# A change to a kernel

A Trainium2 kernel in raw Bass. Each change is traced through the code before it is run; then its result is given, and at the end why.

## The inputs

From the reference program:

~~~python
kernel_name = 'mk_adaln_d1_jaxref_r4_f00bca'
_drawn_inputs = setup_inputs
def setup_inputs(seed: int=0):
    np.random.seed(seed)
    _w = jnp.asarray
    def _L0_attn_setup():
        import jax, jax.numpy as jnp
        import numpy as np
        EPS = 1e-08
        def _combine(c1, c2):
            a1, b1 = c1
            a2, b2 = c2
            return (a1 * a2, a2 * b1 + b2)
        key = jax.random.key(seed)
        ks = jax.random.split(key, 5)
        B, S, D = (4, 512, 256)
        H = 2 * D
        x = jax.random.normal(ks[0], (B, S, D), dtype=jnp.float32)
        rms_scale = jnp.ones((D,), dtype=jnp.float32)
        split_scale = jax.random.uniform(ks[1], (D,), dtype=jnp.float32)
        W_K = jax.random.normal(ks[2], (D, H), dtype=jnp.float32) * D ** (-0.5)
        W_ugg = jax.random.normal(ks[3], (D, 3 * H), dtype=jnp.float32) * D ** (-0.5)
        W_out = jax.random.normal(ks[4], (H, D), dtype=jnp.float32) * H ** (-0.5)
        return {'x': x, 'rms_scale': rms_scale, 'split_scale': split_scale, 'W_K': W_K, 'W_ugg': W_ugg, 'W_out': W_out}
    _L0_attn_in = _L0_attn_setup()
    def _L0_ffn_setup():
        import jax, jax.numpy as jnp
        import numpy as np
        N_EMBED = 256
        FFN_HIDDEN = 1024
        NUM_EXPERTS = 8
        TOP_K = 2
        key = jax.random.key(seed)
        ks = jax.random.split(key, 8)
        d, f, E = (N_EMBED, FFN_HIDDEN, NUM_EXPERTS)
        s_d = 1.0 / np.sqrt(d)
        s_f = 1.0 / np.sqrt(f)
        return {'x': jax.random.normal(ks[0], (2, 512, d), dtype=jnp.float32), 'Wg': jax.random.uniform(ks[1], (d, E), jnp.float32, -s_d, s_d), 'bg': jax.random.uniform(ks[2], (E,), jnp.float32, -s_d, s_d), 'W1': jax.random.uniform(ks[3], (E, d, f), jnp.float32, -s_d, s_d), 'b1': jax.random.uniform(ks[4], (E, f), jnp.float32, -s_d, s_d), 'W2': jax.random.uniform(ks[5], (E, f, d), jnp.float32, -s_f, s_f), 'b2': jax.random.uniform(ks[6], (E, d), jnp.float32, -s_f, s_f)}
    _L0_ffn_in = _L0_ffn_setup()
    _L0_c = _w((lambda *s: np.random.randn(*s).astype(np.float32) * 0.05)(4, 256))
    _L0_wmod = _w((lambda *s: np.random.randn(*s).astype(np.float32) * 0.05)(256, 6 * 256) * 256 ** (-0.5))
    _d = {'L0_attn_x': _L0_attn_in['x'], 'L0_attn_rms_scale': _L0_attn_in['rms_scale'], 'L0_attn_split_scale': _L0_attn_in['split_scale'], 'L0_attn_W_K': _L0_attn_in['W_K'], 'L0_attn_W_ugg': _L0_attn_in['W_ugg'], 'L0_attn_W_out': _L0_attn_in['W_out'], 'L0_ffn_Wg': _L0_ffn_in['Wg'], 'L0_ffn_bg': _L0_ffn_in['bg'], 'L0_ffn_W1': _L0_ffn_in['W1'], 'L0_ffn_b1': _L0_ffn_in['b1'], 'L0_ffn_W2': _L0_ffn_in['W2'], 'L0_ffn_b2': _L0_ffn_in['b2'], 'L0_c': _L0_c, 'L0_wmod': _L0_wmod}
    _x0 = _d['L0_attn_x']
    _d['L0_attn_x'] = jax.random.normal(jax.random.fold_in(jax.random.key(seed), 1), (4, 1024, 256), dtype=_x0.dtype)
    del _x0
    return _d
def setup_inputs(seed=0):
    import zlib
    import numpy as np
    out = dict(_drawn_inputs(seed))
    spreads = {'L0_attn_rms_scale': (1.0, 0.6)}
    factors = {'L0_attn_split_scale': 4.433,
     'L0_attn_W_K': 8.0,
     'L0_ffn_bg': 8.0,
     'L0_ffn_b1': 25.42,
     'L0_ffn_b2': 8.0}
    for name, (base, spread) in spreads.items():
        noise = np.random.default_rng([zlib.crc32(name.encode()), seed]).standard_normal(out[name].shape)
        drawn = base * np.exp(spread * noise) if base else spread * noise
        out[name] = jnp.asarray(drawn.astype(out[name].dtype))
    for name, factor in factors.items():
        out[name] = (out[name] * factor).astype(out[name].dtype)
    return out
~~~

## The kernel

This version passes the check below. Parts that the changes do not touch are left out, as marked.

~~~python
from contextlib import ExitStack
import concourse.bass as bass
# ... lines 3 to 8 stand in the diff
AX = mybir.AxisListType.X
D = 256
H = 512
E = 8
FF = 1024
NF = FF // 128
T = 512
TE = 256
MW = 8
DW = D + MW
NG = 8
NB = 4
TOK = NG * T
CAP = TOK
MAGIC = 0x5F3759DF
def build(nc, x, rms, split, W_K, W_ugg, W_out, Wg, bg, W1, b1, W2, b2, c, wmod, out):
# ... lines 25 to 31 left out
    with ExitStack() as ctx:
        def sem(name):
            return ctx.enter_context(nc.semaphore(name))
        def sb(stack, name, shape, dt=F32):
            return stack.enter_context(nc.sbuf_tensor(name, shape, dt))
        h2all = sb(ctx, "h2all", [128, 4 * NG, DW])
        wraw0 = sb(ctx, "wraw", [128, 4096])
# ... lines 39 to 46 stand in the diff
        sv = sb(ctx, "sv", [128, 2])
        sgc = sb(ctx, "sgc", [128, 8])
        scT = sb(ctx, "scT", [128, 2, NB])
        wg = sb(ctx, "wg", [128, 2, E])
# ... lines 51 to 60 left out
        Lg = sb(ctx, "Lg", [128, 4, E])
        mx1 = sb(ctx, "mx1", [128, 4])
        mx2 = sb(ctx, "mx2", [128, 4])
# ... lines 64 to 71 stand in the diff
        wsum = sb(ctx, "wsum", [128, 2, 4])
        prem = sb(ctx, "prem", [128, 2, MW])
        prex = sb(ctx, "prex", [128, 4, 2, E])
        prei = sb(ctx, "prei", [128, 2, E], I32)
        nf = sb(ctx, "nf", [128, E])
        ncmp = sb(ctx, "ncmp", [128, E, 14])
        kf = sb(ctx, "kf", [128, E])
        kint = sb(ctx, "kint", [128, E], I32)
        nmint = sb(ctx, "nmint", [128, E], I32)
        tp = [ctx.enter_context(nc.psum_tensor(f"tp{i}", [128, 512], F32)) for i in range(2)]
        mm = [ctx.enter_context(nc.psum_tensor(f"mm{i}", [128, 512], F32)) for i in range(4)]
        yb = [ctx.enter_context(nc.psum_tensor(f"yb{i}", [128, 512], F32)) for i in range(2)]
        with ExitStack() as p1:
# ... lines 85 to 98 left out
            cy = sb(p1, "cy", [128, 4])
            og = sb(p1, "og", [128, 2, T])
            oh = sb(p1, "oh", [128, 3, T], F32R)
            ol = sb(p1, "ol", [128, 3, T], F32R)
            h2T = sb(p1, "h2T", [128, 2, T])
        with ExitStack() as p2:
            SH = [None, None]
# ... lines 106 to 131 left out
        wraw = [wraw0[:, :], h2f[:, 0:4096]]
        wat = wraw[0].rearrange("p (c n) -> p c n", c=2)
        em8 = iof[:, 0:32].rearrange("p (j e) -> p j e", j=4)
        ebase = iof[:, 32:64].rearrange("p (j e) -> p j e", j=4)
        thr = iof[:, 64:176].rearrange("p (e m) -> p e m", e=E)
        tq = iof[:, 176:178]
        nom0 = iof[:, 178:180]
        dump = iof[:, 180:196].rearrange("p (j e) -> p j e", j=2)
# ... lines 140 to 147 stand in the diff
        def w(eng, name, n):
            if n > 0:
                eng.wait_ge(S[name], n)
        def bc(ap, j):
            return ap.unsqueeze(1).to_broadcast([128, j, ap.shape[-1]])
        steps = []
        def step(engine):
            def add(fn):
                steps.append((engine, fn))
                return fn
            return add
# ... lines 159 to 163 left out
        def lk(eng, ins, name="ch"):
            count[name] += 1
            n = count[name]
            ins.then_inc(S[name], 1)
            yield
            eng.wait_ge(S[name], n)
# ... lines 170 to 177 left out
        def mod(b, n):
            return mb[:, b % 3, n * D:(n + 1) * D]
# ... lines 180 to 198 left out
        def setup():
            @step("sp")
            def _(e):
# ... lines 202 to 212 left out
                e.dma_start(wg[:, :, :], Wg.rearrange("(c p) n -> p c n", p=128)).then_inc(S["gat"], 16)
# ... lines 214 to 224 left out
                for n in range(E):
                    e.dma_start(Xd[n * CAP:n * CAP + 128, :], zfill).then_inc(S["zf"], 16)
# ... lines 227 to 229 left out
            def _(e):
                e.memset(ident[:, :], 0.0).then_inc(S["cst"], 1)
                e.memset(upper[:, :], 1.0).then_inc(S["cst"], 1)
                e.memset(ones[:, :], 1.0).then_inc(S["cst"], 1)
# ... lines 234 to 239 left out
                e.memset(csum[:, :], 0.0).then_inc(S["cst"], 1)
# ... lines 241 to 251 left out
                e.memset(prem[:, :, :], 0.0).then_inc(S["met"], 1)
                w(e, "met", 1)
                e.memset(prem[:, :, 2:4], -1.0).then_inc(S["met"], 1)
                e.iota(prem[:, :, 4].bitcast(I32), [[128, 2]], base=0, channel_multiplier=1).then_inc(S["met"], 1)
                e.iota(prem[:, :, 5].bitcast(I32), [[0, 2]], base=5, channel_multiplier=0).then_inc(S["met"], 1)
            @step("pe")
            def _(e):
                w(e, "cst", 6)
                w(e, "vec", 64)
                e.transpose(tp[0][:, 0:76], vrow[:, :], ident[0:76, 0:76]).then_inc(S["vT"], 1)
# ... lines 262 to 266 left out
                i.then_inc(S["mod"], 1)
                for n in range(3):
# ... lines 269 to 271 left out
                    i.then_inc(S["mod"], 1)
            @step("act")
            def _(e):
                w(e, "vTc", 1)
                e.activation(sgc[:, :], vT[:, 68:76], ACT.Sigmoid).then_inc(S["sgc"], 1)
            @step("dve")
            def _(e):
                w(e, "vT", 1)
                e.tensor_copy(vT[:, :], tp[0][:, 0:76]).then_inc(S["vTc"], 1)
# ... lines 281 to 288 left out
        def weights_hi(k):
            @step("act")
            def _(e):
                w(e, "wa", 32)
                w(e, "sv", 1)
                e.activation(WH[:, k, :], wat[:, k, :], ACT.Copy, scale=sv[:, k:k + 1]).then_inc(S["wh"], 1)
        def weights_lo(k):
            @step("dve")
            def _(e):
                w(e, "wh", k + 1)
                e.scalar_tensor_tensor(WL[:, k, :], wat[:, k, :], sv[:, k:k + 1], WH[:, k, :].bitcast(F32),
                                       ALU.mult, ALU.subtract).then_inc(S["wl"], 1)
        def weights_out():
            @step("act")
            def _(e):
                w(e, "wo", 16)
                e.activation(WOH[:, :, :], wo_raw, ACT.Copy).then_inc(S["woh"], 1)
            @step("dve")
            def _(e):
                w(e, "woh", 1)
                e.tensor_tensor(WOL[:, :, :], wo_raw, WOH[:, :, :].bitcast(F32), ALU.subtract).then_inc(S["wol"], 1)
        def mod_first():
            @step("dve")
            def _(e):
                w(e, "mod", 1)
                e.tensor_copy(mb[:, 0, 0:D], mm[3][:, 0:D])
                e.tensor_scalar(mb[:, 0, D:2 * D], mm[3][:, D:2 * D], 1.0, None, ALU.add).then_inc(S["md"], 1)
        def mod_rows():
            @step("act")
            def _(e):
                for n in range(3):
                    w(e, "mod", n + 2)
                    e.activation(modr[:, n * 512:(n + 1) * 512], mm[n][0:NB, :], ACT.Copy).then_inc(S["modc"], 1)
# ... lines 322 to 332 left out
            def _(e):
                w(e, "modc", 3)
                one(e)(1)
                one(e)(4)
                weave(guard(e, 2, mtmp[:, 0, :], "ch"), guard(e, 5, mtmp[:, 1, :], "ch2"))
                e.sem_inc(S["modr"], 1)
        def token_columns():
            @step("pool")
            def _(e):
# ... lines 342 to 344 left out
                e.memset(h2all[:, :, D + 6:D + 8], 0.0).then_inc(S["met"], 1)
                e.iota(h2all[:, :, D + 4].bitcast(I32), [[128, 4 * NG]], base=0, channel_multiplier=1)\
                    .then_inc(S["met"], 1)
                e.iota(h2all[:, :, D + 5].rearrange("p (b t) -> p b t", b=NB).bitcast(I32), [[6, NB], [0, 8]], base=5,
                       channel_multiplier=0).then_inc(S["met"], 1)
        def load_expert(e, n):
            raw = wraw[n % 2]
            e.dma_start(raw[:, 0:2048].rearrange("p (c n) -> p c n", c=2),
                        W1[n].rearrange("(c p) n -> p c n", p=128)).then_inc(S[f"raw{n % 2}"], 16)
            e.dma_start(raw[:, 2048:4096].rearrange("p (c n) -> p c n", c=NF),
                        W2[n].rearrange("(c p) n -> p c n", p=128)).then_inc(S[f"raw{n % 2}"], 16)
# ... lines 356 to 363 left out
            def _(e):
                w(e, "s1", g + 1)
                w(e, "t1", g - 2)
                for j in range(4):
                    i = e.activation(hb[:, g % 3, j, :], xb[:, g % 3, j, :], ACT.Identity,
                                     scale=rsn[:, g % 2, 0, j:j + 1], bias=rsn[:, g % 2, 1, j:j + 1])
                i.then_inc(S["z"], 1)
# ... lines 371 to 383 left out
            def _(e):
                w(e, "h", g + 1)
                w(e, "xt", 2 * g)
                w(e, "r", g - 1)
                for j in range(4):
                    i = e.activation(xnb[:, j, :], hb[:, g % 3, j, :], ACT.Square,
                                     accum_out=ss[:, g % 2, j:j + 1])
                i.then_inc(S["sq"], 1)
# ... lines 392 to 402 left out
            def _(e):
                w(e, "r", g + 1)
                for j in range(4):
                    i = e.activation(xnb[:, j, :], hb[:, g % 3, j, :], ACT.Copy, scale=rin[:, g % 2, j:j + 1])
                i.then_inc(S["xn"], 1)
        def xt(g):
# ... lines 409 to 420 left out
            def _(e):
                for k in range(2):
                    w(e, "xt", 2 * g + k + 1)
                    if g >= 2:
                        w(e, "mm", 16 * (g - 1))
                    e.activation(xh[:, g % 2, k, :], tp[k][:, :], ACT.Copy).then_inc(S["xh"], 1)
            @step("dve")
            def _(e):
                for k in range(2):
                    w(e, "xh", 2 * g + k + 1)
                    e.tensor_tensor(xl[:, g % 2, k, :], tp[k][:, :], xh[:, g % 2, k, :].bitcast(F32), ALU.subtract)\
                        .then_inc(S["xl"], 1)
        KINDS = (("sg", 2), ("u", 1), ("k", 0), ("so", 3))
        def main(g, hc, between=None):
            n = 4 * g + hc
            for part in range(2):
                @step("pe")
                def _(e, part=part):
# ... lines 439 to 443 left out
                    for q in range(2 * part, 2 * part + 2):
# ... lines 445 to 452 left out
                        i.then_inc(S["mm"], 1)
# ... lines 454 to 456 left out
            def _(e):
                w(e, "mm", 4 * n + 1)
                w(e, "u", n - 1)
                e.activation(sgi[:, n % 2, :], mm[0][:, :], ACT.Sigmoid).then_inc(S["sg"], 1)
# ... lines 461 to 464 left out
                e.activation(kb[:, hc, 1:T + 1], mm[2][:, :], ACT.Sigmoid).then_inc(S["k"], 1)
                w(e, "mm", 4 * n + 4)
                w(e, "og", n - 1)
                e.activation(sgo[:, n % 2, :], mm[3][:, :], ACT.Sigmoid).then_inc(S["so"], 1)
            @step("dve")
            def _(e):
                w(e, "mm", 4 * n + 2)
                w(e, "sg", n + 1)
                e.tensor_tensor(ub[:, :], mm[1][:, :], sgi[:, n % 2, :], ALU.mult).then_inc(S["u"], 1)
# ... lines 474 to 478 left out
                e.tensor_tensor_scan(ob[:, :], kb[:, hc, 0:T], ub[:, :],
                                     cy[:, hc:hc + 1] if g % 2 else 0.0, ALU.mult, ALU.add).then_inc(S["sc"], 1)
                w(e, "sc", n + 1)
                if g % 2 == 0:
                    link(e, e.tensor_copy(cy[:, hc:hc + 1], ob[:, T - 1:T]))
            @step("dve")
            def _(e):
                w(e, "so", n + 1)
                w(e, "ol", n - 1)
                e.tensor_tensor(og[:, n % 2, :], ob[:, :], sgo[:, n % 2, :], ALU.mult).then_inc(S["og"], 1)
        def split_o(g, hc):
            n = 4 * g + hc
            @step("act")
            def _(e):
# ... lines 493 to 508 stand in the diff
                for j in range(4):
                    o = yb[j // 2][:, (j % 2) * D:(j % 2 + 1) * D]
                    for t, (a, b) in enumerate(((oh, WOH), (oh, WOL), (ol, WOH))):
                        i = e.matmul(o, a[:, n % 3, j * 128:(j + 1) * 128], b[:, hc, :],
                                     start=(hc == 0 and j % 2 == 0 and t == 0), stop=(hc == 3 and t == 2),
                                     skip_group_check=True)
                i.then_inc(S["y"], 1)
        def post(g):
            b = g // 2
            @step("dve")
            def _(e):
# ... lines 520 to 526 left out
                i.then_inc(S["t1"], 1)
            @step("pool" if g < NG - 1 else "dve")
            def _(e):
                w(e, f"mb{b % 3}", 16 * (b // 3 + 1))
                w(e, "t1", g + 1)
                e.tensor_tensor(x2b[:, g % 2, :, :], x2b[:, g % 2, :, :], bc(mod(b, 2), 4), ALU.mult)\
                    .then_inc(S["bas"], 1)
        def add_x(g):
            @step("dve")
            def _(e):
                w(e, "bas", g + 1)
                e.tensor_tensor(x2b[:, g % 2, :, :], x2b[:, g % 2, :, :], xb[:, g % 3, :, :], ALU.add)\
                    .then_inc(S["x2"], 1)
            @step("sp")
            def _(e):
                w(e, "x2", g + 1)
                e.dma_start(rows(out_rows, g), x2b[:, g % 2, :, :]).then_inc(S[f"x2w{g % 2}"], 16)
                if g + 3 < NG:
                    e.dma_start(xb[:, g % 3, :, :], rows(x_rows, g + 3)).then_inc(S[XS[g % 3]], 16)
        def ln2_stats(e, g):
            w(e, "x2", g + 1)
            i = yield from moments(e, x2b[:, g % 2, :, :], 1, rsn2[:, g % 2, :, :], ("z2", g - 1))
            i.then_inc(S["s2"], 1)
        def ln2_h(g):
            b = g // 2
            @step("act")
            def _(e):
                w(e, "s2", g + 1)
                w(e, "wol", 1)
                w(e, "zf", 16 * E)
                for j in range(4):
                    i = e.activation(h2all[:, 4 * g + j, 0:D], x2b[:, g % 2, j, :], ACT.Identity,
                                     scale=rsn2[:, g % 2, 0, j:j + 1], bias=rsn2[:, g % 2, 1, j:j + 1])
                i.then_inc(S["z2"], 1)
            last = g == NG - 1
            @step("dve" if last else "pool")
            def _(e):
# ... lines 564 to 570 stand in the diff
                    w(e, "h2", g + 1)
                    e.dma_start(mb[:, 0, :], modd[3, :].partition_broadcast(128)).then_inc(S["mb0"], 16)
# ... lines 573 to 581 stand in the diff
                                        h2all[:, 4 * g + j, k * 128:(k + 1) * 128], ident[:, :])
                    i.then_inc(S["ht"], 1)
            @step("act")
            def _(e):
                w(e, "lg", g)
# ... lines 587 to 600 stand in the diff
            w(e, "lg", g + 1)
            m1, m2 = mx1[:, :], mx2[:, :]
# ... lines 603 to 605 left out
            def first(src, mx, to):
                yield from lk(e, e.tensor_tensor(rt[:, 0, :, :], src, wide(mx), ALU.is_equal), "ch2")
# ... lines 608 to 614 stand in the diff
            yield from lk(e, e.scalar_tensor_tensor(rt[:, 1, :, :], sel1, -3e38, Lg[:, :, :], ALU.mult, ALU.add), "ch2")
            yield from lk(e, e.tensor_reduce(m2, rt[:, 1, :, :], AX, ALU.max), "ch2")
            yield from first(rt[:, 1, :, :], m2, sel2)
            e.tensor_tensor(selb[:, :, :], sel1, sel2, ALU.add).then_inc(S["m"], 1)
            yield
            w(e, "cw", g)
            e.tensor_tensor(exw[:, :, 0:E], Lg[:, :, :], wide(m1), ALU.subtract)
            yield
            e.tensor_tensor(exw[:, :, E], m2, m1, ALU.subtract).then_inc(S["e1"], 1)
        def sigm(g):
            @step("act")
            def _(e):
                w(e, "e1", g + 1)
                w(e, "cw", g)
                e.activation(sgw[:, :, :], exw[:, :, :], ACT.Sigmoid).then_inc(S["e2"], 1)
        def cweights(e, g):
            hm = h2all[:, 4 * g:4 * g + 4, :]
            w(e, "e2", g + 1)
            yield from lk(e, e.tensor_scalar(exw[:, :, :], sgw[:, :, :], -1.0, 1.0, ALU.mult, ALU.add), "ch3")
            yield from lk(e, e.reciprocal(exw[:, :, :], exw[:, :, :]), "ch3")
            yield from lk(e, e.tensor_tensor(exw[:, :, :], sgw[:, :, :], exw[:, :, :], ALU.mult), "ch3")
            yield from lk(e, e.tensor_reduce(wsum[:, 0, :], exw[:, :, 0:E], AX, ALU.add), "ch3")
            yield from lk(e, e.scalar_tensor_tensor(wsum[:, 1, :], wsum[:, 0, :], 1e-8, exw[:, :, E],
                                                    ALU.mult, ALU.add), "ch3")
            yield from lk(e, e.tensor_scalar(wsum[:, 1, :], wsum[:, 1, :], 1.0, None, ALU.add), "ch3")
            yield from lk(e, e.reciprocal(hm[:, :, D], wsum[:, 1, :]), "ch3")
            e.tensor_tensor(hm[:, :, D + 1], exw[:, :, E], hm[:, :, D], ALU.mult).then_inc(S["cw"], 1)
        def rank(g):
# ... lines 643 to 661 stand in the diff
            yield from lk(e, e.tensor_tensor(rt[:, 3, :, :], rt[:, 2, :, :], sel1, ALU.mult), "ch2")
            hm = h2all[:, 4 * g:4 * g + 4, :]
            w(e, "met", 7)
            yield from lk(e, e.tensor_reduce(hm[:, :, D + 2], rt[:, 3, :, :], AX, ALU.add), "ch2")
            yield from lk(e, e.tensor_tensor(rt[:, 3, :, :], rt[:, 2, :, :], sel2, ALU.mult), "ch2")
# ... lines 667 to 674 stand in the diff
                def wide(v):
                    return v.unsqueeze(2).to_broadcast([128, 2, E])
                x, v = prex[:, 2, :, :], prex[:, 3, :, :]
                link(e, e.tensor_tensor(x, rt[:, 2, 0:2, :], wide(tq), ALU.subtract))
                link(e, e.tensor_tensor(v, x, ebase[:, 0:2, :], ALU.is_ge))
                link(e, e.scalar_tensor_tensor(v, selb[:, 0:2, :], 0.5, v, ALU.is_lt, ALU.mult))
        def empties_where():
            @step("dve")
            def _(e):
# ... lines 684 to 691 left out
                e.tensor_scalar(prei[:, :, :], t, float(DW // MW), float(D // MW), ALU.mult, ALU.add)\
                    .then_inc(S["prei"], 1)
        def empties_put(e, n):
            for j in range(2):
                e.indirect_dma_start(out=Xm, out_offset=bass.IndirectOffsetOnAxis(ap=prei[:, j, n:n + 1], axis=0),
                                     in_=prem[:, j, :], in_offset=None).then_inc(S["pre1" if n else "pre0"], 16)
        def scatter(g, half):
            @step("pool")
            def _(e):
                w(e, "pos", g + 1)
                w(e, "cw", g + 1)
                w(e, "zf", 16 * E)
                for j in range(4 * g + 2 * half, 4 * g + 2 * half + 2):
                    for p in (pos[:, 0, :], pos[:, 1, :]):
# ... lines 706 to 721 stand in the diff
                link(e, e.tensor_reduce(kf[:, :], ncmp[:, :, :], AX, ALU.add))
                e.tensor_scalar(kint[:, :], kf[:, :], 1.0, None, ALU.add).then_inc(S["kr"], 1)
# ... lines 724 to 739 stand in the diff
        def counter(e, engine, names):
            rl = {k: e.alloc_register(f"{engine}_{k}") for k in names}
# ... lines 742 to 749 left out
        def pe_experts(e):
            rl, due = counter(e, "pe", ("g", "hlo", "yev", "xin", "fl"))
            def turn():
                due("xin", 32)
                for k in range(2):
                    for j in range(2):
                        i = e.transpose(tp[k][:, j * 128:(j + 1) * 128], xin[:, j, k * 128:(k + 1) * 128],
                                        ident[:, :])
                    i.then_inc(S["tp2"], 1)
# ... lines 759 to 770 stand in the diff
                        for t, (a, b) in enumerate(((w1h, fh), (w1h, fl), (w1l, fh))):
                            i = e.matmul(mm[f % 4][:, 0:TE], a[:, k, f * 128:(f + 1) * 128], b[:, k, :],
                                         start=(k == 0 and t == 0), stop=(k == 1 and t == 2))
                    i.then_inc(S["l1"], 1)
                def layer2(f):
# ... lines 776 to 778 left out
                    for j in range(2):
                        for t, (a, b) in enumerate(((hh, w2h), (hh, w2l), (hl, w2h))):
                            i = e.matmul(yb[0][:, j * D:(j + 1) * D], a[:, f, j * 128:(j + 1) * 128], b[:, f, :],
                                         start=(f == 0 and j == 0 and t == 0), stop=(f == NF - 1 and t == 2),
                                         skip_group_check=True)
                    i.then_inc(S["l2"], 1)
                def tile(first):
                    due("fl", 2)
                    for f in range(NF):
                        layer1(f)
                        if f >= 4:
                            layer2(f - 4)
                    layer2(NF - 4)
# ... lines 792 to 798 stand in the diff
                for k in range(2):
                    due("tp2", 1)
                    e.activation(fh[:, k, :], tp[k][:, 0:TE], ACT.Copy).then_inc(S["fh"], 1)
# ... lines 802 to 807 stand in the diff
                def tile(first):
                    for f in range(NF):
                        due("l1", 1)
                        due("hlo", 1)
                        due("l2", 1)
                        bias = b1T[:, n * NF + f:n * NF + f + 1]
# ... lines 814 to 821 stand in the diff
            e.reg_mov(rl["l2"], NF)
            e.reg_mov(rl["ch3"], count["ch3"])
            def own(ins):
                ins.then_inc(S["ch3"], 1)
            def part():
                for k in range(2):
                    due("fh", 1)
                    e.tensor_tensor(fl[:, k, :], tp[k][:, 0:TE], fh[:, k, :].bitcast(F32), ALU.subtract)\
                        .then_inc(S["fl"], 1)
                due("xin", 32)
# ... lines 832 to 837 stand in the diff
                    w(e, "b2", 16)
                def high(f):
# ... lines 840 to 842 left out
                def tile(first):
                    a, b, c_ = (wsl[:, q, :, :] for q in range(3))
                    place = xm[:, :, 2:4]
                    small = {
# ... lines 847 to 851 left out
                        5: lambda: e.tensor_scalar(nom[:, :], nom[:, :], float(TE), None, ALU.add),
                    }
                    if first:
                        own(e.tensor_scalar(nom[:, :], nom0, float(n * CAP), None, ALU.add))
                        due("ch3", 1)
                    for f in range(NF):
                        high(f)
                        if f in small:
                            if f > 1:
# ... lines 861 to 871 stand in the diff
                    due("ch3", 1)
                    due("gg", 32)
                    part()
                    due("l2", NF)
                    own(e.tensor_tensor(ysb[:, :, :], yb[0][:, :].rearrange("p (j d) -> p j d", j=2),
                                        bc(b2b[:, n, :], 2), ALU.add))
                    due("ch3", 1)
                    for j in range(2):
# ... lines 880 to 886 stand in the diff
            def load(rows_of):
                due("tp2", 2)
                due("ma", 1)
# ... lines 890 to 904 stand in the diff
                e.reg_mov(r_pos, 0)
                def rows_of(j):
                    e.reg_alu(r_at, r_pos, r_last, ALU.min)
# ... lines 908 to 917 stand in the diff
                    e.indirect_dma_start(out=gbr[:, j, :], out_offset=None, in_=modd.rearrange("b (n d) -> (b n) d", d=D),
                                         in_offset=bass.IndirectOffsetOnAxis(ap=xm[:, j, 5:6].bitcast(I32), axis=0))\
                        .then_inc(S["gg"], 16)
            def add(j):
                e.indirect_dma_start(out=out_rows, out_offset=bass.IndirectOffsetOnAxis(ap=tokb[:, j:j + 1], axis=0),
                                     in_=ysb[:, j, :], in_offset=None, compute_op=ALU.add).then_inc(S["yst"], 16)
            e.sem_inc(S["yf"], 1)
            e.reg_mov(rl["yev"], 1)
            w(e, "x2w0", 16 * (NG // 2))
# ... lines 927 to 931 left out
            for n in range(E):
                def tile(first):
                    due("yev", 1)
                    add(0)
                    gather()
                    due("yst", 16)
# ... lines 938 to 954 stand in the diff
                load_expert(e, 1)
                w(e, "z2", NG)
                w(e, "x2w0", 16 * (NG // 2))
                w(e, "x2w1", 16 * (NG // 2))
                e.dma_start(b2b[:, :, :].rearrange("p e d -> p (e d)"),
                            b2.rearrange("e d -> (e d)").partition_broadcast(128)).then_inc(S["b2"], 16)
        def do(g, *parts):
            for fn, *args in parts:
                if 0 <= g < NG:
                    fn(g, *args)
        def dve(*chains):
            chains = [(fn, g) for g, fn in chains if 0 <= g < NG]
            @step("dve")
            def _(e):
                weave(*(fn(e, g) for fn, g in chains))
# ... lines 970 to 978 left out
        mod_rows()
# ... lines 980 to 986 stand in the diff
            do(g, (main, 0))
# ... lines 988 to 994 stand in the diff
            dve((g - 2, ln2_stats), (g - 3, top2))
            do(g, (main, 1), (split_o, 0))
            do(g - 1, (project, 3))
# ... lines 998 to 1024 stand in the diff
            e.activation(b1T[:, :], vT[:, 0:64], ACT.Copy).then_inc(S["b1T"], 1)
# ... lines 1026 to 1034 left out
        def _(e):
            emit("sp", e)
        @block.gpsimd
        def _(e):
            emit("pool", e)
        @block.scalar
        def _(e):
            emit("act", e)
        @block.tensor
        def _(e):
            emit("pe", e)
        @block.vector
        def _(e):
            emit("dve", e)
# ... lines 1049 to 1064 left out
~~~

## The check

Each version is built for the chip and then run in the instruction-level simulator with its race detector on. The run must end, and the outputs must be finite and agree with the reference within bounds. A version can fail by a data race, a semaphore race, a deadlock, NaN or inf, wrong values, a read of memory that it has not written, or a refusal by the build. The simulator fills memory that was never written with NaN and refuses most reads of bytes that still belong to an earlier tile.

## Change 1, to the kernel above

~~~diff
--- before.py
+++ after.py
@@ -3,6 +3,7 @@
 from concourse import mybir
 F32 = mybir.dt.float32
 F32R = mybir.dt.float32r
+BF16 = mybir.dt.bfloat16
 I32 = mybir.dt.int32
 ALU = mybir.AluOpType
 ACT = mybir.ActivationFunctionType
@@ -39,8 +40,8 @@
         mb = sb(ctx, "mb", [128, 3, 6 * D])
         x2b = sb(ctx, "x2b", [128, 2, 4, D])
         ident = sb(ctx, "ident", [128, 128])
-        upper = sb(ctx, "upper", [128, 128])
-        ones = sb(ctx, "ones", [128, 128])
+        upper = sb(ctx, "upper", [128, 128], BF16)
+        ones = sb(ctx, "ones", [128, 128], BF16)
         zcol = sb(ctx, "zcol", [128, 1])
         vrow = sb(ctx, "vrow", [76, 128])
         vT = sb(ctx, "vT", [128, 76])
@@ -64,8 +65,8 @@
         rt = sb(ctx, "rt", [128, 4, 4, E])
         rmin = sb(ctx, "rmin", [128, 4])
         sel = sb(ctx, "sel", [128, 2, 4, E])
-        selb = sb(ctx, "selb", [128, 4, E])
-        csum = sb(ctx, "csum", [128, E])
+        selb = sb(ctx, "selb", [128, 4, E], BF16)
+        csum = sb(ctx, "csum", [128, E], BF16)
         pos = sb(ctx, "pos", [128, 2, 4 * NG], I32)
         exw = sb(ctx, "exw", [128, 4, E + 1])
         sgw = sb(ctx, "sgw", [128, 4, E + 1])
@@ -140,8 +141,8 @@
         names = ("xa", "xb_", "xc", "wa", "wo", "wmod", "vec", "gat", "b2", "cst", "iota", "vT", "vTc", "sgc", "scT", "sv",
                  "mod", "md", "modc", "modr", "modw", "mb0", "mb1", "mb2", "zs", "zf", "wh", "wl", "woh", "wol", "b1T",
                  "s1", "z", "h", "sq", "r", "xn", "xt", "xh", "xl", "bas", "mm", "sg", "k", "so", "u", "w", "sc",
-                 "og", "oh", "ol", "cy", "y", "t1", "x2", "x2w0", "x2w1", "s2", "z2", "h2", "ht", "he", "lg", "m",
-                 "la", "rk", "rr", "pos", "scat0", "scat1", "nc", "kr", "ch", "ch2", "ach", "pch", "e1", "e2", "cw", "prei", "pre0", "pre1", "met", "ma", "gg", "ch3", "tick_pool", "tick_sp", "raw0", "raw1", "sph", "spl",
+                 "og", "oh", "ol", "ol_", "cy", "y", "t1", "x2", "x2w0", "x2w1", "s2", "z2", "h2", "h2_", "ht", "he", "lg", "m",
+                 "la", "rk", "rr", "pos", "scat0", "scat1", "cs", "nc", "kr", "ch", "ch2", "ach", "pch", "e1", "e2", "cw", "prei", "pre0", "pre1", "met", "ma", "gg", "ch3", "tick_pool", "tick_sp", "raw0", "raw1", "sph", "sph2", "spl", "spl2",
                  "xin", "tp2", "fh", "fl", "l1", "g", "hlo", "l2", "yev", "yst", "yf", "fin",
                  )
         S = {n: sem("s_" + n) for n in names}
@@ -493,16 +494,21 @@
                 w(e, "og", n + 1)
                 w(e, "y", n - 2)
                 e.activation(oh[:, n % 3, :], og[:, n % 2, :], ACT.Copy).then_inc(S["oh"], 1)
-            @step("pool")
+            @step("pool" if n < 4 * NG - 1 else "dve")
             def _(e):
                 w(e, "oh", n + 1)
+                if n == 4 * NG - 1:
+                    w(e, "y", n - 2)
+                name = "ol" if n < 4 * NG - 1 else "ol_"
                 e.tensor_tensor(ol[:, n % 3, :], og[:, n % 2, :], oh[:, n % 3, :].bitcast(F32), ALU.subtract)\
-                    .then_inc(S["ol"], 1)
+                    .then_inc(S[name], 1)
         def project(g, hc):
             n = 4 * g + hc
             @step("pe")
             def _(e):
-                w(e, "ol", n + 1)
+                w(e, "ol", min(n + 1, 4 * NG - 1))
+                if n == 4 * NG - 1:
+                    w(e, "ol_", 1)
                 w(e, "wol", 1)
                 if hc == 0:
                     w(e, "t1", g)
@@ -564,7 +570,7 @@
                 w(e, "z2", g + 1)
                 hv = h2all[:, 4 * g:4 * g + 4, 0:D]
                 link(e, e.tensor_tensor(hv, hv, bc(mod(b, 4), 4), ALU.mult), "ch" if last else "pch")
-                e.tensor_tensor(hv, hv, bc(mod(b, 3), 4), ALU.add).then_inc(S["h2"], 1)
+                e.tensor_tensor(hv, hv, bc(mod(b, 3), 4), ALU.add).then_inc(S["h2_" if last else "h2"], 1)
             @step("sp")
             def _(e):
                 if g == 1:
@@ -573,9 +579,10 @@
         def turn_h(g):
             @step("pe")
             def _(e):
-                w(e, "h2", g + 1)
+                w(e, "h2", min(g + 1, NG - 1))
+                w(e, "h2_", g - NG + 2)
                 w(e, "xl", 2 * min(g + 4, NG))
-                w(e, "rr", g)
+                w(e, "rr", min(g, NG - 2))
                 for k in range(2):
                     for j in range(4):
                         i = e.transpose(tp[k][:, j * 128:(j + 1) * 128],
@@ -587,14 +594,22 @@
                 for k in range(2):
                     w(e, "ht", 2 * g + k + 1)
                     e.activation(h2T[:, k, :], tp[k][:, :], ACT.Copy).then_inc(S["he"], 1)
+        def at_logits(g):
+            return tp[0][:, 0:4 * E] if g < NG - 2 else mm[2][:, 0:4 * E]
+        def at_places(g):
+            return tp[0][:, 128:160] if g < NG - 2 else mm[3][:, 0:4 * E]
         def logits(g):
             @step("pe")
             def _(e):
                 w(e, "he", 2 * g + 2)
                 w(e, "gat", 32)
+                if g >= NG - 2:
+                    w(e, "k", 4 * NG)
+                    w(e, "m", g)
+                o = at_logits(g)
                 for j in range(4):
                     for k in range(2):
-                        i = e.matmul(tp[0][:, j * E:(j + 1) * E], h2T[:, k, j * 128:(j + 1) * 128], wg[:, k, :],
+                        i = e.matmul(o[:, j * E:(j + 1) * E], h2T[:, k, j * 128:(j + 1) * 128], wg[:, k, :],
                                      start=(k == 0), stop=(k == 1))
                 i.then_inc(S["lg"], 1)
         def top2(e, g):
@@ -608,7 +623,7 @@
                 yield from lk(e, e.tensor_tensor(rt[:, 0, :, :], rt[:, 0, :, :], em8, ALU.mult), "ch2")
                 yield from lk(e, e.tensor_reduce(rmin[:, :], rt[:, 0, :, :], AX, ALU.min), "ch2")
                 yield from lk(e, e.tensor_tensor(to, em8, wide(rmin[:, :]), ALU.is_equal), "ch2")
-            yield from lk(e, e.tensor_tensor(Lg[:, :, :], tp[0][:, 0:4 * E].rearrange("p (j e) -> p j e", j=4),
+            yield from lk(e, e.tensor_tensor(Lg[:, :, :], at_logits(g).rearrange("p (j e) -> p j e", j=4),
                                              bc(bgb[:, :], 4), ALU.add), "ch2")
             yield from lk(e, e.tensor_reduce(m1, Lg[:, :, :], AX, ALU.max), "ch2")
             yield from first(Lg[:, :, :], m1, sel1)
@@ -643,19 +658,23 @@
             @step("pe")
             def _(e):
                 w(e, "m", g + 1)
+                w(e, "cs", g)
                 w(e, "cst", 7)
                 flat = selb[:, :, :].rearrange("p j e -> p (j e)")
-                o = tp[0]
-                e.matmul(o[:, 128:160], upper[:, :], flat, start=True, stop=False, skip_group_check=True)
+                if g >= NG - 2:
+                    w(e, "so", 4 * NG)
+                    w(e, "rr", g)
+                o = at_places(g)
+                e.matmul(o, upper[:, :], flat, start=True, stop=False, skip_group_check=True)
                 for q in range(1, 4):
-                    e.matmul(o[:, 128 + E * q:160], ones[:, :], flat[:, 0:E * (4 - q)], start=False, stop=False,
+                    e.matmul(o[:, E * q:4 * E], ones[:, :], flat[:, 0:E * (4 - q)], start=False, stop=False,
                              skip_group_check=True)
-                e.matmul(o[:, 128:160], ones[:, :], bc(csum[:, :], 4), start=False, stop=True,
+                e.matmul(o, ones[:, :], bc(csum[:, :], 4), start=False, stop=True,
                          skip_group_check=True).then_inc(S["rk"], 1)
         def place(e, g):
             w(e, "rk", g + 1)
             sel1, sel2 = (sel[:, q, :, :] for q in range(2))
-            e.tensor_tensor(rt[:, 2, :, :], tp[0][:, 128:160].rearrange("p (j e) -> p j e", j=4), ebase, ALU.add)\
+            e.tensor_tensor(rt[:, 2, :, :], at_places(g).rearrange("p (j e) -> p j e", j=4), ebase, ALU.add)\
                 .then_inc(S["rr"], 1)
             yield
             w(e, "rr", g + 1)
@@ -667,8 +686,9 @@
             yield from lk(e, e.tensor_reduce(hm[:, :, D + 3], rt[:, 3, :, :], AX, ALU.add), "ch2")
             e.tensor_copy(pos[:, :, 4 * g:4 * g + 4], hm[:, :, D + 2:D + 4].rearrange("p j q -> p q j"))\
                 .then_inc(S["pos"], 1)
+            w(e, "cs", g)
             yield from lk(e, e.tensor_reduce(kf[:, :], selb[:, :, :].rearrange("p j e -> p e j"), AX, ALU.add), "ch2")
-            yield from lk(e, e.tensor_tensor(csum[:, :], csum[:, :], kf[:, :], ALU.add), "ch2")
+            e.tensor_tensor(csum[:, :], csum[:, :], kf[:, :], ALU.add).then_inc(S["cs"], 1)
         def empties():
             @step("dve")
             def _(e):
@@ -706,16 +726,13 @@
                         e.indirect_dma_start(out=Xd, out_offset=bass.IndirectOffsetOnAxis(ap=p[:, j:j + 1], axis=0),
                                              in_=h2all[:, j, :], in_offset=None).then_inc(S[f"scat{g // 4}"], 16)
         def counts():
-            @step("dve")
-            def _(e):
-                e.tensor_copy(nf[:, :], csum[:, :]).then_inc(S["nc"], 1)
             @step("pe")
             def _(e):
+                w(e, "cs", NG)
+                e.matmul(tp[1][:, 0:E], ones[:, :], csum[:, :], start=True, stop=True).then_inc(S["nc"], 1)
+            @step("dve")
+            def _(e):
                 w(e, "nc", 1)
-                e.matmul(tp[1][:, 0:E], ones[:, :], nf[:, :], start=True, stop=True).then_inc(S["nc"], 1)
-            @step("dve")
-            def _(e):
-                w(e, "nc", 2)
                 link(e, e.tensor_copy(nf[:, :], tp[1][:, 0:E]))
                 link(e, e.tensor_tensor(ncmp[:, :, :], nf[:, :].unsqueeze(2).to_broadcast([128, E, 14]), thr,
                                         ALU.is_gt))
@@ -724,16 +741,23 @@
                 e.tensor_scalar(nmint[:, :], nf[:, :], -128.0, 0.0, ALU.add, ALU.max).then_inc(S["kr"], 1)
         def split_hi(e, n, q):
             r = slice(q * 512, (q + 1) * 512)
-            if q == 0:
+            if q in (0, 4):
                 w(e, f"raw{n % 2}", 32 * (n // 2 + 1))
-            e.tensor_copy(SH[n % 2][:, r], wraw[n % 2][:, r]).then_inc(S["sph"], 1)
+            if q < 4:
+                e.tensor_copy(SH[n % 2][:, r], wraw[n % 2][:, r]).then_inc(S["sph"], 1)
+            else:
+                e.activation(SH[n % 2][:, r], wraw[n % 2][:, r], ACT.Copy).then_inc(S["sph2"], 1)
         def split_lo(e, n, q):
             r = slice(q * 512, (q + 1) * 512)
-            w(e, "sph", 8 * n + q + 1)
+            w(e, "sph" if q < 4 else "sph2", 4 * n + q % 4 + 1)
             e.tensor_tensor(SL[n % 2][:, r], wraw[n % 2][:, r], SH[n % 2][:, r].bitcast(F32), ALU.subtract)\
-                .then_inc(S["spl"], 1)
-        def tiles(e, n, tile):
-            k_n = e.value_load(kint[0:1, n:n + 1], min_val=1, max_val=CAP // TE - 1)
+                .then_inc(S["spl" if n == 0 or q < 5 else "spl2"], 1)
+        def split_done(e, n):
+            w(e, "spl", 8 + 5 * n)
+            w(e, "spl2", 3 * n)
+        def counts_of(e):
+            return [e.value_load(kint[0:1, n:n + 1], min_val=1, max_val=CAP // TE - 1) for n in range(E)]
+        def tiles(e, k_n, tile):
             tile(True)
             with e.Fori(0, k_n):
                 tile(False)
@@ -759,12 +783,13 @@
             e.reg_mov(rl["hlo"], 2)
             e.sem_inc(S["l2"], NF)
             w(e, "kr", 2)
+            ks = counts_of(e)
             turn()
             for n in range(E):
                 s = n % 2
                 w1h, w1l = (t[s][:, 0:2048].rearrange("p (c n) -> p c n", c=2) for t in (SH, SL))
                 w2h, w2l = (t[s][:, 2048:4096].rearrange("p (c n) -> p c n", c=NF) for t in (SH, SL))
-                w(e, "spl", 8 * (n + 1))
+                split_done(e, n)
                 def layer1(f):
                     due("g", 1)
                     for k in range(2):
@@ -792,7 +817,7 @@
                     turn()
                     for f in range(NF - 3, NF):
                         layer2(f)
-                tiles(e, n, tile)
+                tiles(e, ks[n], tile)
         def act_experts(e):
             rl, due = counter(e, "act", ("l1", "hlo", "l2", "tp2"))
             def part():
@@ -802,6 +827,7 @@
             e.reg_mov(rl["tp2"], 2)
             e.sem_inc(S["g"], 4)
             w(e, "kr", 2)
+            ks = counts_of(e)
             part()
             w(e, "b1T", 1)
             for n in range(E):
@@ -814,8 +840,10 @@
                         e.activation(h32[:, f % 2, :], mm[f % 4][:, 0:TE], ACT.Gelu_apprx_tanh, bias=bias)
                         e.activation(hh[:, f, :], mm[f % 4][:, 0:TE], ACT.Gelu_apprx_tanh, bias=bias)\
                             .then_inc(S["g"], 1)
+                        if first and n + 1 < E and f >= 4:
+                            split_hi(e, n + 1, f)
                     part()
-                tiles(e, n, tile)
+                tiles(e, ks[n], tile)
         def dve_experts(e):
             rl, due = counter(e, "dve", ("g", "fh", "l2", "yf", "xin", "gg", "ch3"))
             e.reg_mov(rl["g"], 4)
@@ -832,6 +860,7 @@
                 e.tensor_copy(xm[:, :, :], xin[:, :, D:DW]).then_inc(S["ma"], 1)
             e.sem_inc(S["hlo"], 2)
             e.sem_inc(S["yev"], 1)
+            ks = counts_of(e)
             part()
             for n in range(E):
                 if n == 0:
@@ -861,11 +890,12 @@
                                 due("ch3", 1)
                             own(small[f]())
                         if first and n + 1 < E:
-                            split_hi(e, n + 1, f)
-                            if f:
-                                split_lo(e, n + 1, f - 1)
+                            if f < 4:
+                                split_hi(e, n + 1, f)
+                            if f in (2, 3, 5, 6):
+                                split_lo(e, n + 1, (2, 3, 5, 6).index(f))
                     if first and n + 1 < E:
-                        split_lo(e, n + 1, NF - 1)
+                        split_lo(e, n + 1, 4)
                     due("ch3", 1)
                     due("yf", 1)
                     own(e.tensor_copy(tokb[:, :], xm[:, :, 4].bitcast(I32)))
@@ -880,7 +910,7 @@
                         i = e.scalar_tensor_tensor(ysb[:, j, :], ysb[:, j, :], wB[:, j:j + 1], gbr[:, j, :],
                                                    ALU.mult, ALU.mult)
                     i.then_inc(S["yev"], 1)
-                tiles(e, n, tile)
+                tiles(e, ks[n], tile)
         def sp_experts(e):
             r_pos, r_at, r_last = (e.alloc_register("sp_" + k) for k in ("pos", "at", "last"))
             rl, due = counter(e, "sp", ("tp2", "ma"))
@@ -890,15 +920,13 @@
                 for j in range(2):
                     e.dma_start(xin[:, j, :], rows_of(j)).then_inc(S["xin"], 16)
             w(e, "kr", 2)
+            ks = counts_of(e)
             w(e, "scat0", 16 * 4 * NG)
             w(e, "scat1", 16 * 4 * NG)
             w(e, "pre0", 32)
             e.sem_inc(S["tp2"], 2)
             e.sem_inc(S["ma"], 1)
             for n in range(E):
-                if n + 2 < E:
-                    w(e, "spl", 8 * (n + 1))
-                    load_expert(e, n + 2)
                 if n == 1:
                     w(e, "pre1", 32 * (E - 1))
                 e.reg_load(r_last, nmint[0:1, n:n + 1])
@@ -908,10 +936,16 @@
                     e.reg_add(r_at, r_at, n * CAP)
                     e.reg_add(r_pos, r_pos, 128)
                     return Xd[bass.ds(e.snap(r_at, min_val=0, max_val=E * CAP - 128), 128), :]
-                tiles(e, n, lambda first: load(rows_of))
+                def tile(first):
+                    load(rows_of)
+                    if first and n + 2 < E:
+                        split_done(e, n)
+                        load_expert(e, n + 2)
+                tiles(e, ks[n], tile)
             load(lambda j: Xd[0:128, :])
         def pool_experts(e):
             rl, due = counter(e, "pool", ("yev", "ma", "yst", "gg"))
+            ks = counts_of(e)
             def gather():
                 due("ma", 1)
                 for j in range(2):
@@ -938,17 +972,25 @@
                     add(1)
                     due("yst", 16)
                     e.sem_inc(S["yf"], 1)
-                tiles(e, n, tile)
+                    if first and n + 1 < E:
+                        for q in range(5, 8):
+                            split_lo(e, n + 1, q)
+                tiles(e, ks[n], tile)
             due("gg", 32)
         def first_expert():
-            @step("dve")
+            @step("act")
             def _(e):
                 w(e, "mm", 16 * NG)
+                for q in range(4, 8):
+                    split_hi(e, 0, q)
+            @step("dve")
+            def _(e):
+                w(e, "mm", 16 * NG)
+                for q in range(4):
+                    split_hi(e, 0, q)
                 for q in range(8):
-                    split_hi(e, 0, q)
-                    if q:
-                        split_lo(e, 0, q - 1)
-                split_lo(e, 0, 7)
+                    split_lo(e, 0, q)
+        def second_expert():
             @step("sp")
             def _(e):
                 w(e, "scat0", 16 * 4 * NG)
@@ -980,7 +1022,9 @@
         ln1_xn(0)
         weights_lo(1)
         xt(0)
-        for g in range(NG + 5):
+        for g in range(NG):
+            if g == 2:
+                token_columns()
             do(g - 3, (turn_h,))
             dve((g + 1, ln1_stats))
             do(g - 4, (scatter, 1))
@@ -988,7 +1032,6 @@
             if g == 0:
                 weights_out()
                 mod_guards()
-                token_columns()
             do(g - 1, (split_o, 3), (project, 2))
             do(g - 3, (logits,))
             do(g + 1, (ln1_h,))
@@ -998,27 +1041,58 @@
             do(g - 3, (rank,))
             do(g + 1, (ln1_sq,))
             do(g - 3, (sigm,))
-            if g - 2 < NG - 1:
-                do(g - 2, (ln2_h,))
+            do(g - 2, (ln2_h,))
             dve((g + 1, ln1_norm), (g - 3, place), (g - 3, cweights))
             if g == 3:
                 empties()
-            if g - 2 == NG - 1:
-                do(g - 2, (ln2_h,))
             do(g - 1, (post,))
             do(g, (main, 2), (split_o, 1), (project, 0))
             do(g + 1, (ln1_xn,))
             do(g - 3, (scatter, 0))
             do(g - 1, (add_x,))
             do(g, (main, 3, lambda: do(g + 1, (xt,))), (split_o, 2), (project, 1))
-            if g == NG + 1:
-                first_expert()
+        g = NG - 1
+        split_o(g, 3)
+        turn_h(g - 2)
+        scatter(g - 3, 1)
+        project(g, 2)
+        project(g, 3)
+        logits(g - 2)
+        dve((g - 1, ln2_stats))
+        ln2_h(g - 1)
+        post(g)
+        add_x(g)
+        second_expert()
+        dve((g, ln2_stats), (g - 2, top2))
+        rank(g - 2)
+        sigm(g - 2)
+        dve((g - 2, place), (g - 2, cweights))
+        ln2_h(g)
+        scatter(g - 2, 0)
+        scatter(g - 2, 1)
+        turn_h(g - 1)
+        logits(g - 1)
+        turn_h(g)
+        dve((g - 1, top2))
+        rank(g - 1)
+        sigm(g - 1)
+        logits(g)
+        dve((g - 1, place), (g - 1, cweights))
+        scatter(g - 1, 0)
+        scatter(g - 1, 1)
+        dve((g, top2))
+        rank(g)
+        sigm(g)
+        dve((g, place), (g, cweights))
+        scatter(g, 0)
+        scatter(g, 1)
         counts()
         empties_where()
         @step("pool")
         def _(e):
             w(e, "prei", 1)
             empties_put(e, 0)
+        first_expert()
         @step("act")
         def _(e):
             w(e, "kr", 2)
~~~

### Trace

**Step 1, the hunks in order.**
- `BF16`: `upper`, `ones`, `selb` and `csum` become bf16.
- New semaphores: `ol_`, `h2_`, `cs`, `sph2`, `spl2`.
- `split_o`/`project`: the low part of n=31 moves to DVE under `ol_`.
- `ln2_h`/`turn_h`: the last group signals `h2_`; the `rr` wait is capped at 6.
- `at_logits`/`at_places`: groups 6 and 7 use `mm[2]` and `mm[3]` instead of `tp[0]`.
- `rank`/`place`: `csum` is ordered by `cs`.
- `counts`: the matmul reads `csum` directly; `nc` now reaches 1.
- `split_hi`/`split_lo`: shared among DVE, ACT and Pool.
- `counts_of`: eight `value_load`s per engine, taken early.
- SP loads expert n+2 inside the first tile.
- `token_columns` moves to g=2, the schedule's tail is unrolled, and `first_expert` comes last.

**Step 2, bf16.** Do the values stay exact? `selb` is `sel1 + sel2`, one-hot sums, so 0 or 1. Per partition `csum` grows by at most 4 per group, so at most 32; bf16 holds that exactly. `upper` and `ones` hold 0 and 1. In `rank` both operands of each matmul are bf16 and PSUM accumulates fp32, which the Trainium skill's PSUM page gives as the matmul's output type. `kf`, the reduction's output, stays fp32. In `counts`, `ones` and `csum` are both bf16. Any use of `ones` in the lines left out is not visible.

**Step 3, `cs`.** `csum[...].then_inc(S["cs"], 1)` gives 1..8. `rank(g)` waits `w(e, "cs", g)` before reading `csum`, while `place(g)` waits `rk >= g+1` before rewriting it. `kf` is rewritten by the next `place` after `w(e, "cs", g)`. For g=0 the memset is ordered by `cst 7` on PE and then `rk 1`. `counts` reuses `kf` after `nc 1`, which PE raises after `cs 8`. No access is left loose.

**Step 4, `ol` and `h2`.** Pool raises `ol` for n=0..30, so 31. `project` waits `min(n+1, 31)`, and n=31 also waits `ol_ 1`. The visible wait `w(e, "ol", n - 1)` needs at most 30. Pool raises `h2` seven times. `turn_h(6)` waits `h2 7` and `h2_ 0`; `turn_h(7)` waits `h2 7` and `h2_ 1`. Each count is reached, and each semaphore has one incrementing engine.

**Step 5, is `rr` capped at 6 enough for `turn_h(7)`?** It overwrites `tp[0]` and `tp[1]`. The last places in `tp[0]` are group 5's, evacuated at `rr 6`. ACT also reads group 6's transposes there. PE order in the tail is `turn_h(6)`, `logits(6)`, `turn_h(7)`, and `logits(6)` has `w(e, "he", 2 * g + 2)` = 14, so both copies are complete before PE goes on. ACT rewrites `h2T` only after `w(e, "lg", g)` = 7. That closes the suspected bank conflict.

**Step 6, `mm[2]` and `mm[3]`.** `logits(6)` waits `k 32`, the last sigmoid read of `mm[2]`, and `logits(7)` waits `m 7`, so `top2(6)` has read its logits. `rank(6)` waits `so 32` and `rr 6`; `rank(7)` waits `rr 7`, after `place(6)` read `mm[3]`. Each logits column group finishes before the next start flag clears bits. In `rank` only the first matmul has a start, the rest accumulate on set bits. The experts' reuse of these banks follows `kr 2`, itself after `cs 8`.

**Step 7, does the tail cover every group and terminate?** The loop ends with `turn_h` at 4, `ln2_h` at 5, `post` at 6, scatter half 0 at 4 and half 1 at 3. The tail supplies 5, 6, 7; 6, 7; 7; (4,1) and then 5 to 7.

PE runs turn 5, project (7,2), (7,3), logits 5, rank 5, turn 6, logits 6, turn 7, rank 6, logits 7, rank 7. DVE runs `ol_`, stats 6, post 7, add 7, stats 7 with top2 5, place 5, `h2_`, top2 6, place 6, top2 7, place 7. `h2_` needs `z2 8`, which ACT issues after `sigm(5)`; that needs top2 5 only. `turn_h(7)` on ACT precedes `sigm(6)`, but its `ht 16` needs only `h2_` and `rr 6`. No cycle appears.

**Step 8, `second_expert` earlier in SP.** Scatters of groups 0..3 make 32 DMAs, 512 = `16*4*NG` on `scat0`. All four groups are scattered inside the loop. `h2f[:, 0:4096]` ends at 4096/264 = 15.5 token slots, inside groups 0..3, so later groups' writes miss it. The `z2 NG` wait then holds SP, yet no later SP instruction feeds `z2`.

`token_columns` at g=2 still precedes `place(0)` at g=3, which waits `met 7` (4 + 3). Its own waits are left out.

**Step 9, split counts.** For n=0 DVE raises `spl` 8 times. For later n it does q=0..4 (five) and Pool does q=5..7 (three). `split_done(n)` waits 8+5n and 3n: 8 and 0, 13 and 3, last 43 and 21. `sph` and `sph2` grow by 4 per expert.

At n=0, DVE's f=2 waits `sph 5`, raised at f=0. Its q=4 waits `sph2 5`, ACT's f=4. Pool waits 6, 7, 8, reached at f=5, 6, 7. `q in (0, 4)` gives ACT its own `raw` wait.

**Step 10, slot reuse.** Could ACT overwrite `SH[(n+1)%2]` while PE still reads expert n-1? At f=4 ACT has passed `due("l1", 1)` for expert n, and PE issued every matmul of n-1 earlier. The TensorE page has matmuls completing in program order. Pool's `SL` write follows `sph2`, hence the same fact; DVE passed `due("l2", NF)`. SP's load of n+2 over `wraw[n % 2]` follows `split_done(n)`, which covers every reader.

Does `split_done` inside SP's tile block? `load(rows_of)` comes first, so PE's `turn()` at the end of n-1 gets `xin`. The wait needs Pool's first tile of n-1, whose gather concerns the following tile of n-1, already loaded because `min_val=1` gives a second tile. It progresses.

**Step 11, `first_expert` over phase-one memory.** `SH` and `SL` may alias `og`, `oh`, `ol`, `h2T`; the exact layout is left out. ACT arrives after `sigm(7)`, so after `e1 8`, which follows `lg 8`. PE issued all projects before `logits(7)`, and they waited on `ol 31` and `ol_`. DVE's own phase-one work precedes `e1 8`. Readers are finished on both engines.

**Step 12, early `value_load`.** PE, ACT and SP load after `w(e, "kr", 2)`. Pool's `ks = counts_of(e)` has no such wait: can it read `kint` early? Pool previously executed `w(e, "prei", 1)`; DVE raises `prei` in `empties_where`, issued after `kint`, and the VectorE queue is strict FIFO. DVE itself loads before `part()`, but `split_lo` of expert 0 waited on `sph 4`, an increment of a later DVE instruction. Both are ordered. The register count per engine rises by eight; the Trainium skill does not give a limit.

**Step 13, operand legality.** ACT `Copy` into `SH` matches `WH`; Pool subtraction into `SL` touches SBUF only, as `ol` did. No Pool operand lies in PSUM.

**Step 14, weighing.** No fault was found. The riskiest new access is Pool's unguarded load of `kint`, closed by `w(e, "prei", 1)`; next is `turn_h(7)` with `rr` capped, closed by `he 14` in `logits(6)`. What remains is the unseen lines, chiefly other users of `ones`, and register room. The forecast is a pass.

Verdict before the run: it passes the check (chance of passing: 85 in 100).

### Result

The version passed the check.

## Why change 1 passed

A near version failed with a semaphore race:

~~~text
SemaphoreRace: PE (I-5569) waits for semaphore $150 s_ol >= 31, which can be met by Pool (I-1019) (incremented it to 31) and also by DVE (I-9666) (incremented it to 32): on hardware the wait may pass after either.
~~~

From that version to this one:

~~~diff
--- before.py
+++ after.py
@@ -142,5 +142,5 @@
                  "mod", "md", "modc", "modr", "modw", "mb0", "mb1", "mb2", "zs", "zf", "wh", "wl", "woh", "wol", "b1T",
                  "s1", "z", "h", "sq", "r", "xn", "xt", "xh", "xl", "bas", "mm", "sg", "k", "so", "u", "w", "sc",
-                 "og", "oh", "ol", "cy", "y", "t1", "x2", "x2w0", "x2w1", "s2", "z2", "h2", "ht", "he", "lg", "m",
+                 "og", "oh", "ol", "ol_", "cy", "y", "t1", "x2", "x2w0", "x2w1", "s2", "z2", "h2", "h2_", "ht", "he", "lg", "m",
                  "la", "rk", "rr", "pos", "scat0", "scat1", "cs", "nc", "kr", "ch", "ch2", "ach", "pch", "e1", "e2", "cw", "prei", "pre0", "pre1", "met", "ma", "gg", "ch3", "tick_pool", "tick_sp", "raw0", "raw1", "sph", "sph2", "spl", "spl2",
                  "xin", "tp2", "fh", "fl", "l1", "g", "hlo", "l2", "yev", "yst", "yf", "fin",
@@ -500,11 +500,14 @@
                 if n == 4 * NG - 1:
                     w(e, "y", n - 2)
+                name = "ol" if n < 4 * NG - 1 else "ol_"
                 e.tensor_tensor(ol[:, n % 3, :], og[:, n % 2, :], oh[:, n % 3, :].bitcast(F32), ALU.subtract)\
-                    .then_inc(S["ol"], 1)
+                    .then_inc(S[name], 1)
         def project(g, hc):
             n = 4 * g + hc
             @step("pe")
             def _(e):
-                w(e, "ol", n + 1)
+                w(e, "ol", min(n + 1, 4 * NG - 1))
+                if n == 4 * NG - 1:
+                    w(e, "ol_", 1)
                 w(e, "wol", 1)
                 if hc == 0:
@@ -568,5 +571,5 @@
                 hv = h2all[:, 4 * g:4 * g + 4, 0:D]
                 link(e, e.tensor_tensor(hv, hv, bc(mod(b, 4), 4), ALU.mult), "ch" if last else "pch")
-                e.tensor_tensor(hv, hv, bc(mod(b, 3), 4), ALU.add).then_inc(S["h2"], 1)
+                e.tensor_tensor(hv, hv, bc(mod(b, 3), 4), ALU.add).then_inc(S["h2_" if last else "h2"], 1)
             @step("sp")
             def _(e):
@@ -577,5 +580,6 @@
             @step("pe")
             def _(e):
-                w(e, "h2", g + 1)
+                w(e, "h2", min(g + 1, NG - 1))
+                w(e, "h2_", g - NG + 2)
                 w(e, "xl", 2 * min(g + 4, NG))
                 w(e, "rr", min(g, NG - 2))
~~~

The change hands the low-part subtraction of n = 31 from Pool to DVE (`@step("pool" if n < 4 * NG - 1 else "dve")`). This is where it could most easily break: DVE's work for n = 31 is not ordered after Pool's for n = 30. DVE waits for `oh` 32 and `y` 29, and its earlier `og` step waits for `so` 32 and, by `w(e, "ol", n - 1)`, for no more than `ol` 30.

In the near version both engines incremented `ol`. The message names PE I-5569 waiting for `s_ol >= 31`, which Pool I-1019 (to 31) or DVE I-9666 (to 32) can meet. The waiter is likely `project` for n = 30, since n + 1 = 31. If DVE counted first, PE could read `ol[:, n % 3, :]` for n = 30 before Pool wrote it.

`name = "ol" if n < 4 * NG - 1 else "ol_"` leaves `ol` with 31 increments, all Pool's. `project` waits `min(n + 1, 4 * NG - 1)`, and `ol_` 1 for n = 31. Before the change Pool made every increment.

`h2` gets the same treatment through `h2_`. The kernel before the change already shared `h2` between Pool and DVE and passed; whether sharing it alone would be refused in the new order is not run. The rule behind the message: an increment that a wait does not count, but that can meet it in place of one that it counts, must be ordered after the wait or after the increments that the wait counts.

The trace in hindsight. Step 4 decided it: it counts 31 Pool increments of `ol` and notes that each semaphore has one incrementing engine. Step 14 ranks Pool's `kint` load as riskiest instead.

Two steps hold a false sentence. Step 7 says "its `ht 16` needs only `h2_` and `rr 6`"; `turn_h(7)` also waits `h2` 7 and `xl` 16, and `logits(6)` ahead of it on PE waits `k` 32, `he` 14 and `m` 6. All are met, so no cycle results. Step 12 says the register count per engine "rises by eight"; the old `tiles` already called `value_load` once per expert, so the number of loads stays eight and only the number of values held at once grows.

Step 11 rests on the left-out layout of `SH` and `SL`. Step 12 uses a strict FIFO as completion, with parts of `empties_where` left out. The pass settles register room and the unseen users of `ones` for the build and simulator, not for a chip.

To carry over. When one instruction of a counted series moves to another engine, check whether it can increment before the old engine's last one; if nothing orders it after that one or after the waits that do not count it, give it its own semaphore and cap the old waits at the old engine's count.
